# A change to a kernel

A Trainium2 kernel in raw Bass for eight cores. Each change is traced through the code before it is run; then its result is given, and at the end why.

## The inputs

From the reference program:

~~~python
kernel_name = 'mk_seq_preln_d1_jaxref_1024_f5beac'
def setup_inputs(seed: int = 0):
    np.random.seed(seed)
    _w = jnp.asarray
    def _L0_attn_setup():
        import jax, jax.numpy as jnp
        import numpy as np
        HEADS = 16
        key = jax.random.key(seed)
        k0, k1, k2, k3 = jax.random.split(key, 4)
        B, S, E, D = (4, 2048, 1024, 64)
        return {'x': jax.random.normal(k0, (B, S, E), dtype=jnp.float32), 'Wq': jax.random.normal(k1, (E, D), dtype=jnp.float32) * E ** (-0.5), 'Wk': jax.random.normal(k2, (E, D), dtype=jnp.float32) * E ** (-0.5), 'Wv': jax.random.normal(k3, (E, D), dtype=jnp.float32) * E ** (-0.5)}
    _L0_attn_in = _L0_attn_setup()
    def _L0_ffn_setup():
        import jax, jax.numpy as jnp
        import numpy as np
        DIM = 1024
        def _reference_tuple_inner(x, W_r, W_k, W_v, mu_r, mu_k):
            B, T, C = x.shape
            x_prev = jnp.concatenate([jnp.zeros((B, 1, C), x.dtype), x[:, :-1, :]], axis=1)
            xr = mu_r * x + (1.0 - mu_r) * x_prev
            xk = mu_k * x + (1.0 - mu_k) * x_prev
            r = jax.nn.sigmoid(jnp.einsum('btc,dc->btd', xr, W_r))
            k = jnp.einsum('btc,dc->btd', xk, W_k)
            k_act = jnp.square(jax.nn.relu(k))
            out = r * jnp.einsum('btc,dc->btd', k_act, W_v)
            new_state = x[:, -1, :]
            return (out, new_state)
        key = jax.random.key(seed)
        ks = jax.random.split(key, 6)
        B, T, C = (8, 2048, DIM)
        x = jax.random.normal(ks[0], (B, T, C), dtype=jnp.float32)
        s = 1.0 / np.sqrt(C)
        W_r = jax.random.uniform(ks[1], (C, C), jnp.float32, -s, s)
        W_k = jax.random.uniform(ks[2], (C, C), jnp.float32, -s, s)
        W_v = jax.random.uniform(ks[3], (C, C), jnp.float32, -s, s)
        mu_r = jax.random.uniform(ks[4], (C,), jnp.float32)
        mu_k = jax.random.uniform(ks[5], (C,), jnp.float32)
        return {'x': x, 'W_r': W_r, 'W_k': W_k, 'W_v': W_v, 'mu_r': mu_r, 'mu_k': mu_k}
    _L0_ffn_in = _L0_ffn_setup()
    _d = {
        "L0_attn_x": _L0_attn_in["x"],
        "L0_attn_Wq": _L0_attn_in["Wq"],
        "L0_attn_Wk": _L0_attn_in["Wk"],
        "L0_attn_Wv": _L0_attn_in["Wv"],
        "L0_ffn_W_r": _L0_ffn_in["W_r"],
        "L0_ffn_W_k": _L0_ffn_in["W_k"],
        "L0_ffn_W_v": _L0_ffn_in["W_v"],
        "L0_ffn_mu_r": _L0_ffn_in["mu_r"],
        "L0_ffn_mu_k": _L0_ffn_in["mu_k"],
    }
    _x0 = _d["L0_attn_x"]
    _d["L0_attn_x"] = jax.random.normal(jax.random.fold_in(jax.random.key(seed), 1), (4, 4096, 1024), dtype=_x0.dtype)
    del _x0
    return _d
~~~

## The kernel

This version passes the check below. Parts that the changes do not touch are left out, as marked.

~~~python
import numpy as np
from contextlib import ExitStack
import concourse.bass as bass
import concourse.mybir as mybir
from concourse.bass_utils import run_bass_kernel_spmd
F32 = mybir.dt.float32
BF16 = mybir.dt.bfloat16
AF = mybir.ActivationFunctionType
ALU = mybir.AluOpType
AX = mybir.AxisListType
S = 4096
C = 1024
D = 64
CT = 8
KT = 32
TT = 32
TOWN = 16
EPS = 1e-5
RC = 1.0 / C
NX = [1, 1, 1, 1, 2, 2, 4, 4, 4, 4, 4, 4]
NB = 64
T_PIECE = 30
T_TR = 25
T_MX = 40
T_EXP = {512: 77, 1024: 110}
T_FILL = {512: 25, 1024: 40}
FBLK = [1, 2, 3, 0]
LN2SEQ = [3] + list(range(4, 16)) + [0, 1, 2]
LN2OUT = list(range(16))
_PROGRAM_CACHE = {}
def t_after(i, h):
    if i % 4 == 3 and h == 2:
        return (i - 3) // 2
    if i % 4 == 1 and h == 0 and i > 5:
        return (i - 3) // 2
    return None
def unit_counts(groups):
    units = [u for g in groups for u in g]
    ends = [sum(len(g) for g in groups[:n + 1]) for n in range(len(groups))]
    after = {}
# ... lines 41 to 43 left out
    for i in range(4, TT):
        for h in range(4):
            credit += T_PIECE
            if t_after(i, h) is not None:
                credit += T_TR
            if h == 2 and i % 4 == 1 and i > 5:
# ... lines 50 to 88 left out
def build_program():
    nc = bass.Bass("TRN2", target_bir_lowering=False)
    x_in = nc.dram_tensor("x_in", [2048, C], F32, kind="ExternalInput").ap()
    xt_in = nc.dram_tensor("xt_in", [TT, 128, C], F32, kind="ExternalInput").ap()
    wqkv_in = nc.dram_tensor("wqkv_in", [128, CT * 192], F32, kind="ExternalInput").ap()
    wr_in = nc.dram_tensor("wr_in", [128, 8 * C], F32, kind="ExternalInput").ap()
    wk_in = nc.dram_tensor("wk_in", [128, 8 * C], F32, kind="ExternalInput").ap()
    wv2_in = nc.dram_tensor("wv2_in", [128, 8 * C], F32, kind="ExternalInput").ap()
    mu_in = nc.dram_tensor("mu_in", [128, 16], F32, kind="ExternalInput").ap()
    xh_in = nc.dram_tensor("xh_in", [128, 8], F32, kind="ExternalInput").ap()
    hmask_in = nc.dram_tensor("hmask_in", [128, 1], F32, kind="ExternalInput").ap()
    id_in = nc.dram_tensor("id_in", [128, 128], F32, kind="ExternalInput").ap()
    y_out = nc.dram_tensor("y_out", [2048, C], F32, kind="ExternalOutput").ap()
    groups = unit_order()
    units = [u for g in groups for u in g]
    NU = len(units)
# ... lines 105 to 111 left out
    for n, g in enumerate(groups):
        for u in g:
# ... lines 114 to 120 left out
            if u[1] == 3072:
                halo_unit[u[0]] = e_
            cnt += 2 if u[2] == 1024 else 1
            ps_after.append(cnt)
    mx_first = {}
# ... lines 126 to 134 left out
    for u in range(NU):
        if u >= NF2:
            f_of.append((u - NF2 + 2) % 3)
            f_off.append(0)
            continue
        if units[u][2] == 1024:
            bank += bank % 2
# ... lines 142 to 162 left out
    with ctx:
        identf = e(nc.sbuf_tensor("identf", [128, 128], F32))
        identb = e(nc.sbuf_tensor("identb", [128, 128], BF16))
        identc = e(nc.sbuf_tensor("identc", [128, 128], BF16))
        onesb = e(nc.sbuf_tensor("onesb", [128, 128], BF16))
        wmean = e(nc.sbuf_tensor("wmean", [128, 192], F32))
        gj = e(nc.sbuf_tensor("gj", [128, 2, 128], BF16))
        mu = e(nc.sbuf_tensor("mu", [128, 16], F32))
        hmask = e(nc.sbuf_tensor("hmask", [128, 1], F32))
        xh = e(nc.sbuf_tensor("xh", [128, 8], F32))
        onesf = e(nc.sbuf_tensor("onesf", [128, 128], F32))
        mhalf = e(nc.sbuf_tensor("mhalf", [128, 2], F32))
        dumb = e(nc.sbuf_tensor("dumb", [128, 4], F32))
        nmean = e(nc.sbuf_tensor("nmean", [128, TT], F32))
        ssq = e(nc.sbuf_tensor("ssq", [128, TT], F32))
        vpe = e(nc.sbuf_tensor("vpe", [128, TT], F32))
        rstd = e(nc.sbuf_tensor("rstd", [128, TT], F32))
        so = e(nc.sbuf_tensor("so", [128, TOWN], F32))
        sp = e(nc.sbuf_tensor("sp", [128, TOWN], F32))
        nmean2 = e(nc.sbuf_tensor("nmean2", [128, TOWN], F32))
        vpe2 = e(nc.sbuf_tensor("vpe2", [128, TOWN], F32))
        rstd2 = e(nc.sbuf_tensor("rstd2", [128, TOWN], F32))
        nmr2 = e(nc.sbuf_tensor("nmr2", [128, TOWN], F32))
        negm = e(nc.sbuf_tensor("negm", [128, KT], F32))
        ellp = e(nc.sbuf_tensor("ellp", [128, KT * 8], F32))
        ell = e(nc.sbuf_tensor("ell", [128, KT], F32))
        rell = e(nc.sbuf_tensor("rell", [128, KT], F32))
        hx = e(nc.sbuf_tensor("hx", [128, 16], F32))
        hs = e(nc.sbuf_tensor("hs", [128, 8], F32))
        hz = e(nc.sbuf_tensor("hz", [128, 8], F32))
        junkL = e(nc.sbuf_tensor("junkL", [128, 3, 1024 + KT], BF16))
        def opens(cms):
            return [cm.__enter__() for cm in cms]
        def closes(cms):
            for cm in reversed(cms):
                cm.__exit__(None, None, None)
        wc_cm = [nc.sbuf_tensor("wqkvc", [128, CT, 194], BF16)]
        wqkvc, = opens(wc_cm)
        closes(wc_cm)
        vs = e(nc.sbuf_tensor("vs", [128, KT * D], BF16))
        xf_cm = [nc.sbuf_tensor("xf", [128, TOWN, D], F32)]
        xf, = [e(cm) for cm in xf_cm]
        p0_cm = [nc.sbuf_tensor("P0", [128, 16, 2048], BF16)]
        P0, = opens(p0_cm)
        closes(p0_cm)
        w_cm = [nc.sbuf_tensor("wqkvf", [128, CT, 192], F32),
                nc.sbuf_tensor("wqkvb", [128, CT, 192], BF16)]
        wqkvf, wqkvb = opens(w_cm)
        closes(w_cm)
        x1_cm = [nc.sbuf_tensor("x1", [128, TOWN, C], F32)]
        x1, = [e(cm) for cm in x1_cm]
        r1a_cm = [nc.sbuf_tensor("xT", [128, TT, CT, 128], BF16)]
        xT, = opens(r1a_cm)
        closes(r1a_cm)
        r1b_cm = [nc.sbuf_tensor("wr", [128, 8, C], BF16),
                  nc.sbuf_tensor("wk", [128, 8, C], BF16),
                  nc.sbuf_tensor("wv2", [128, 8, C], BF16),
                  nc.sbuf_tensor("z1T", [128, 8, 1040], BF16)]
        wr, wk, wv2, z1T = [e(cm) for cm in r1b_cm]
        fold_cm = [nc.sbuf_tensor("fold", [128, 896], F32),
                   nc.sbuf_tensor("qq", [128, 4, 2, 128], BF16),
                   nc.sbuf_tensor("vt", [128, KT, D], BF16)]
        fold, qq, vt = opens(fold_cm)
        closes(fold_cm)
        r1c_cm = [nc.sbuf_tensor("xr", [128, 8, 512], BF16),
                  nc.sbuf_tensor("z1", [128, 2, C], BF16),
                  nc.sbuf_tensor("z1k", [128, C], BF16),
                  nc.sbuf_tensor("fill1", [128, 448], F32)]
        xr, z1, z1k, _f1 = [e(cm) for cm in r1c_cm]
        r2a_cm = [nc.sbuf_tensor("qk", [128, 2, S], BF16),
                  nc.sbuf_tensor("Prot", [128, 4, 2048], BF16),
                  nc.sbuf_tensor("junk", [128, 3, 1024], BF16)]
        qk, Prot, junk = opens(r2a_cm)
        closes(r2a_cm)
        qk1, qk2 = qk[:, 0, :], qk[:, 1, :]
        r2b_cm = [nc.sbuf_tensor("dxk", [128, 2, 8, 512], BF16),
                  nc.sbuf_tensor("rr", [128, 4, C], BF16),
                  nc.sbuf_tensor("ka", [128, 8, 512], BF16),
                  nc.sbuf_tensor("tmp", [128, C], F32),
                  nc.sbuf_tensor("out_tok", [128, TOWN, D], F32),
                  nc.sbuf_tensor("rl", [128, 2, 1024], BF16)]
# ... lines 244 to 246 left out
        F = [e(nc.psum_tensor(f"F{i}", [128, 1024], F32)) for i in range(2)]
        tx_cm = [nc.psum_tensor(f"tx{i}", [128, 8, 128], BF16) for i in range(2)]
        tx = opens(tx_cm)
        closes(tx_cm)
        pj_cm = [nc.psum_tensor(f"pj{i}", [128, 512], F32) for i in range(4)]
        pj = opens(pj_cm)
        closes(pj_cm)
        mt_cm = [nc.psum_tensor(f"mt{i}", [128, 2, 512], BF16) for i in range(4)]
        mt = opens(mt_cm)
        closes(mt_cm)
        F.append(e(nc.psum_tensor("F2", [128, 1024], F32)))
        tb_cm = [nc.psum_tensor(f"tb{i}", [128, 8, 128], BF16) for i in range(2)]
        tb = opens(tb_cm)
        closes(tb_cm)
        tf_cm = [nc.psum_tensor(f"tf{i}", [128, 512], F32) for i in range(2)]
        tf = opens(tf_cm)
        closes(tf_cm)
        mxp = pj[3]
        mxt = mt[3][:, :, 0:256]
        acc = e(nc.psum_tensor("acc", [128, TOWN, D], F32))
        sem = lambda name: e(nc.semaphore(name))
        D_ID = sem("D_ID")
        D_W = sem("D_W")
        D_C = sem("D_C")
        D_XT = [sem(f"D_XT{s}") for s in range(len(NX))]
        D_R = [sem(f"D_R{t}") for t in range(TOWN)]
        D_WR = sem("D_WR")
        D_WK = sem("D_WK")
        D_WV2 = sem("D_WV2")
        D_T2 = [sem(f"D_T2{i}") for i in range(2)]
        D_Y = sem("D_Y")
        V_C = sem("V_C")
        P_CS = sem("P_CS")
        V_W = sem("V_W")
        P_PR = sem("P_PR")
        V_ST = sem("V_ST")
        G_ST = sem("G_ST")
        V_E = sem("V_E")
        V_V = sem("V_V")
        P_T = sem("P_T")
        V_T = sem("V_T")
        P_MX = sem("P_MX")
        V_MX = sem("V_MX")
        P_S = sem("P_S")
        A_EXP = sem("A_EXP")
        V_VS = sem("V_VS")
        P_O = sem("P_O")
        A_TOK = sem("A_TOK")
        G_XF = sem("G_XF")
        V_X1 = sem("V_X1")
        V_ST2 = sem("V_ST2")
        R_ST2 = sem("R_ST2")
        V_NM = sem("V_NM")
        A_SD = sem("A_SD")
        A_Z1 = sem("A_Z1")
        P_T2 = sem("P_T2")
        V_T2 = sem("V_T2")
        A_T2 = sem("A_T2")
        G_C0 = sem("G_C0")
        V_D = sem("V_D")
        V_XR = sem("V_XR")
        V_XK = sem("V_XK")
        P_R = sem("P_R")
        A_SIG = sem("A_SIG")
        P_K = sem("P_K")
        A_RL = sem("A_RL")
        A_KA = sem("A_KA")
        P_F = sem("P_F")
        V_TMP = sem("V_TMP")
        V_Y = sem("V_Y")
        P_H = sem("P_H")
        V_H = sem("V_H")
        G_H = sem("G_H")
        block = e(nc.Block())
        def own_p(kt):
            return P0[:, kt, :] if kt < 16 else Prot[:, kt % 4, :]
        xt_of = [n for n, w in enumerate(NX) for _ in range(w)]
        xt_at = [sum(NX[:n]) for n in range(len(NX))]
        def vkt(kt):
            return vt[:, kt, :]
        c_blk = lambda q: 16 + 512 * (FBLK[q] % 2)
        xr_n = lambda q, j: 8 + j if q == 0 else 2 * q + 10 + j // 2
        xk_n = lambda q: 8 + q
        LN2GRP = [(3, 8), (8, 16), (0, 3)]
        ln2_grp = lambda t_: 0 if 3 <= t_ < 8 else 1 if t_ >= 8 else 2
        x1_n = lambda q, j: 2 + 4 * q + j
        NP2 = 3
        X1SEQ = [1, 0, 2, 3, 4]
        vx1_n = lambda s: (X1SEQ.index(s) if s < 5 else s) + 1
        LASTCS = [slice(0, 512), slice(512, 768), slice(768, 1024)]
        last_f = lambda cs: tf[0][:, 0:256] if cs.start == 768 else f_unit("V", 3, 3)[:, cs]
        FSEQ = []
        for q in range(4):
            FSEQ += [(kind, q, i) for kind in "RKV" for i in range(4)]
        f_at = {p: i for i, p in enumerate(FSEQ)}
        f_unit = lambda *p: F[f_at[p] % 3]
        t2_n = lambda s: 16 * ((s - NP2) // 2 + 1)
        @block.sync
        def _(sy):
            sy.dma_start(out=wqkvf[:, :, :].rearrange("p a b -> p (a b)"),
                         in_=wqkv_in).then_inc(D_W, 16)
            sy.dma_start(out=identf[:, :], in_=id_in).then_inc(D_ID, 16)
            sy.dma_start(out=mu[:, :], in_=mu_in).then_inc(D_C, 16)
            sy.dma_start(out=hmask[:, :], in_=hmask_in).then_inc(D_C, 16)
            sy.dma_start(out=xh[:, :], in_=xh_in).then_inc(D_C, 16)
            for t_ in range(TOWN):
                sy.wait_ge(P_O, out_pos[t_] + 1)
                sy.dma_start(out=x1[:, t_, :],
                             in_=x_in[t_ * 128:(t_ + 1) * 128, :]).then_inc(D_R[t_], 16)
            for s in range(NP2, 5):
                c0 = 16 + 128 * (LN2SEQ[s] % 8)
                sy.wait_ge(A_Z1, s + 1)
                sy.dma_start_transpose(out=z1T[:, :, c0:c0 + 128],
                                       in_=z1[:, s % 2, :]).then_inc(D_T2[s % 2], 16)
            for q in range(4):
                if q < 3:
                    for j in range(4):
                        s = x1_n(q + 1, j) - 1
                        t_ = LN2SEQ[s] if s < 16 else 3
                        c0 = 16 + 128 * (t_ % 8)
                        if s < 16:
                            sy.wait_ge(A_Z1, s + 1)
                        else:
                            sy.wait_ge(D_T2[s % 2], t2_n(s - 2))
                        if q >= 1:
                            sy.wait_ge(V_XK, xk_n(q - 1))
                        sy.dma_start_transpose(
                            out=z1T[:, :, c0:c0 + 128],
                            in_=z1[:, s % 2, :] if s < 16 else z1k[:, :]
                            ).then_inc(D_T2[s % 2], 16)
                for j in range(4):
                    t_ = 4 * FBLK[q] + j
                    for h, cs in enumerate(LASTCS if 4 * q + j == 15 else [slice(0, C)]):
                        sy.wait_ge(V_Y, 4 * q + j + 1 + h)
                        sy.dma_start(out=y_out[t_ * 128:(t_ + 1) * 128, cs],
                                     in_=x1[:, t_, cs]).then_inc(D_Y, 16)
            sy.wait_ge(D_Y, 16 * (TOWN + 2))
        @block.gpsimd
        def _(g):
            for n, w in enumerate(NX):
                i = xt_at[n]
                g.dma_start(out=xT[:, i:i + w, :, :].rearrange("p n a b -> p n (a b)"),
                            in_=xt_in[i:i + w].rearrange("n p c -> p n c")).then_inc(D_XT[n], 16)
            g.wait_ge(V_C, 1)
            for i in range(TT):
                g.wait_ge(V_ST, 3 * i + 3)
                g.tensor_tensor(rstd[:, i:i + 1], vpe[:, i:i + 1], mhalf[:, 0:1],
                                ALU.pow).then_inc(G_ST, 1)
            g.wait_ge(P_PR, TT)
            g.dma_start(out=wr[:, :, :].rearrange("p a b -> p (a b)"),
                        in_=wr_in).then_inc(D_WR, 16)
            for t_ in range(TOWN):
                g.wait_ge(D_R[t_], 16)
                n = 4 * t_
                g.tensor_tensor(fold[:, 0:512], x1[:, t_, 0:512], x1[:, t_, 512:1024],
                                ALU.add).then_inc(G_XF, 1)
                g.wait_ge(G_XF, n + 1)
                g.tensor_tensor(fold[:, 512:768], fold[:, 0:256], fold[:, 256:512],
                                ALU.add).then_inc(G_XF, 1)
                g.wait_ge(G_XF, n + 2)
                g.tensor_tensor(fold[:, 768:896], fold[:, 512:640], fold[:, 640:768],
                                ALU.add).then_inc(G_XF, 1)
                g.wait_ge(G_XF, n + 3)
                g.tensor_tensor(xf[:, t_, :], fold[:, 768:832], fold[:, 832:896],
                                ALU.add).then_inc(G_XF, 1)
                if t_ == 4:
                    g.dma_start(out=wk[:, :, :].rearrange("p a b -> p (a b)"),
                                in_=wk_in).then_inc(D_WK, 16)
                if t_ == 8:
                    g.dma_start(out=wv2[:, :, :].rearrange("p a b -> p (a b)"),
                                in_=wv2_in).then_inc(D_WV2, 16)
            for i in (1, 2):
                a, b = LN2GRP[i]
                g.wait_ge(V_ST2, 7 * i + 6)
                g.wait_ge(R_ST2, i)
                g.tensor_tensor(rstd2[:, a:b], vpe2[:, a:b],
                                bass.AP(mhalf, 0, [[2, 128], [0, b - a]]),
                                ALU.pow).then_inc(R_ST2, 1)
            g.wait_ge(D_T2[0], t2_n(4))
            g.wait_ge(V_XK, xk_n(0))
            g.tensor_copy(z1T[:, :, 15:16], z1T[:, :, 1039:1040]).then_inc(G_C0, 1)
            g.wait_ge(V_H, 7)
            g.tensor_tensor(hs[:, 4:5], hs[:, 3:4], mhalf[:, 0:1], ALU.pow).then_inc(G_H, 1)
        @block.vector
        def _(v):
            v.memset(mhalf[:, :], -0.5).then_inc(V_C, 1)
            v.memset(onesb[:, :], 1.0).then_inc(V_C, 1)
            v.memset(dumb[:, :], 0.0).then_inc(V_C, 1)
            v.memset(onesf[:, :], 1.0).then_inc(V_C, 1)
            v.memset(wqkvc[:, :, 192:194], 1.0).then_inc(V_W, 1)
            v.wait_ge(D_ID, 16)
            v.tensor_copy(identb[:, :], identf[:, :]).then_inc(V_C, 1)
            v.tensor_scalar(identc[:, :], identf[:, :], RC, None, ALU.mult).then_inc(V_C, 1)
            v.wait_ge(D_W, 16)
            for h in range(2):
                v.tensor_copy(wqkvb[:, 4 * h:4 * h + 4, :],
                              wqkvf[:, 4 * h:4 * h + 4, :]).then_inc(V_W, 1)
            v.wait_ge(P_CS, 1)
            v.tensor_scalar(wmean[:, :], mxp[:, 0:192], RC, None, ALU.mult).then_inc(V_W, 1)
            v.wait_ge(V_W, 4)
            for h in range(2):
                v.tensor_tensor(wqkvc[:, 4 * h:4 * h + 4, 0:192], wqkvf[:, 4 * h:4 * h + 4, :],
                                bass.AP(wmean, 0, [[192, 128], [0, 4], [1, 192]]),
                                ALU.subtract).then_inc(V_W, 1)
            def stats(i):
                b = pj[i % 3]
                v.wait_ge(P_PR, i + 1)
                v.tensor_scalar(nmean[:, i:i + 1], b[:, 192:193], -RC, None,
                                ALU.mult).then_inc(V_ST, 1)
                v.scalar_tensor_tensor(gj[:, i % 2, :], b[:, 256:384], EPS * C, identc[:, :],
                                       ALU.add, ALU.mult,
                                       accum_out=ssq[:, i:i + 1]).then_inc(V_ST, 1)
                v.wait_ge(V_ST, 3 * i + 2)
                v.scalar_tensor_tensor(vpe[:, i:i + 1], nmean[:, i:i + 1], nmean[:, i:i + 1],
                                       ssq[:, i:i + 1], ALU.mult, ALU.subtract,
                                       reverse1=True).then_inc(V_ST, 1)
            def qkv_evac(i):
                v.wait_ge(G_ST, i + 1)
                if i >= 4:
                    v.wait_ge(P_T, i // 2 - 1)
                v.tensor_scalar(qq[:, i % 4, :, :],
                                bass.AP(pj[i % 3], 0, [[512, 128], [0, 2], [1, 128]]),
                                rstd[:, i:i + 1], None, ALU.mult).then_inc(V_E, 1)
                v.tensor_scalar(vt[:, i, :], pj[i % 3][:, 128:192], rstd[:, i:i + 1], None,
                                ALU.mult).then_inc(V_V, 1)
            def t_evac(p):
                v.wait_ge(P_T, p + 1)
                v.tensor_copy(qk[:, :, 256 * p:256 * p + 256],
                              mxt[:, :, :]).then_inc(V_T, 1)
            def mx(n):
                v.wait_ge(P_MX, n + 1)
                v.reduce_max(negm[:, 4 * n:4 * n + 4],
                             mxp[:, :].rearrange("p (a b) -> p a b", b=128),
                             axis=AX.X, negate=True).then_inc(V_MX, 1)
# ... lines 481 to 499 left out
            for kt in range(KT):
# ... lines 501 to 506 left out
                v.tensor_scalar(vs[:, kt * D:(kt + 1) * D], vkt(kt),
                                rell[:, kt:kt + 1], None, ALU.mult).then_inc(V_VS, 1)
            def ln2_x1(s):
                t_ = LN2SEQ[s]
                v.wait_ge(D_R[t_], 16)
                v.wait_ge(G_XF, 4 * t_ + 4)
                v.tensor_tensor(
                    x1[:, t_, :], x1[:, t_, :],
                    bass.AP(out_tok, t_ * D, [[TOWN * D, 128], [0, 16], [1, D]]),
                    ALU.add).then_inc(V_X1, 1)
            def ln2_stats(i):
# ... lines 518 to 525 left out
                v.scalar_tensor_tensor(w, xf[:, a:b, :], 0.125, o,
                                       ALU.mult, ALU.add).then_inc(V_ST2, 1)
                v.wait_ge(V_ST2, n + 1)
                v.scalar_tensor_tensor(od, bass.AP(so, a, [[TOWN, 128], [1, b - a], [0, D]]),
                                       -1.0 / D, o, ALU.mult, ALU.add).then_inc(V_ST2, 1)
                v.wait_ge(V_ST2, n + 3)
                v.tensor_tensor(w, w, od, ALU.mult).then_inc(V_ST2, 1)
                v.wait_ge(V_ST2, n + 4)
                v.reduce_sum(sp[:, a:b], w, axis=AX.X).then_inc(V_ST2, 1)
                v.wait_ge(V_ST2, n + 5)
                v.scalar_tensor_tensor(vpe2[:, a:b], sp[:, a:b], 1.0 / D, vpe[:, a:b],
                                       ALU.mult, ALU.add).then_inc(V_ST2, 1)
                v.scalar_tensor_tensor(nmean2[:, a:b], so[:, a:b], -1.0 / D, nmean[:, a:b],
                                       ALU.mult, ALU.add).then_inc(V_ST2, 1)
            def ln2_shift(i):
                a, b = LN2GRP[i]
                if i == 0:
                    v.wait_ge(A_SD, 1)
                    v.reciprocal(rstd2[:, a:b], vpe2[:, a:b]).then_inc(R_ST2, 1)
                v.wait_ge(V_ST2, 7 * i + 7)
                v.wait_ge(R_ST2, i + 1)
                v.tensor_tensor(nmr2[:, a:b], nmean2[:, a:b], rstd2[:, a:b],
                                ALU.mult).then_inc(V_NM, 1)
            def mix_d(c0, w, o, q, n_d):
                v.tensor_tensor(dxk[:, q % 2, :, o:o + w], z1T[:, :, c0:c0 + w],
                                z1T[:, :, c0 - 1:c0 + w - 1], ALU.subtract).then_inc(V_D, 1)
                v.wait_ge(V_D, n_d)
            def mix_r(c0, w, o, q):
                for ct in range(CT):
                    ins = v.scalar_tensor_tensor(
                        xr[:, ct, o:o + w], dxk[:, q % 2, ct, o:o + w], mu[:, ct:ct + 1],
                        z1T[:, ct, c0 - 1:c0 + w - 1], ALU.mult, ALU.add)
                    if ct == CT - 1 or q == 0 and o == 0:
                        ins.then_inc(V_XR, 1)
            def mix_k(q):
                c0 = c_blk(q)
                v.wait_ge(V_XR, xr_n(q, 3))
                for ct in range(CT):
                    ins = v.scalar_tensor_tensor(
                        dxk[:, q % 2, ct, :], dxk[:, q % 2, ct, :], mu[:, 8 + ct:9 + ct],
                        z1T[:, ct, c0 - 1:c0 + 511], ALU.mult, ALU.add)
                    if ct == CT - 1 or q == 0:
                        ins.then_inc(V_XK, 1)
            def mix_half(q, h):
                c0 = c_blk(q) + 256 * h
                for s in (x1_n(q, 2 * h) - 1, x1_n(q, 2 * h + 1) - 1):
                    v.wait_ge(D_T2[s % 2], t2_n(s))
                mix_d(c0, 256, 256 * h, q, 3 + 2 * q + h)
                v.wait_ge(P_R, 4 * (q - 1) + 2 * h + 2)
                mix_r(c0, 256, 256 * h, q)
            def result(q, j):
# ... lines 577 to 581 left out
                if 4 * q + j < 15:
                    v.tensor_tensor(tmp[:, :], f_unit("V", q, j)[:, :], rr[:, j, :],
                                    ALU.mult).then_inc(V_TMP, 1)
                    v.wait_ge(V_TMP, 4 * q + j + 1)
                    v.tensor_tensor(x1[:, t_, :], x1[:, t_, :], tmp[:, :],
                                    ALU.add).then_inc(V_Y, 1)
                else:
                    for h, cs in enumerate(LASTCS):
                        v.wait_ge(P_F, 16 + h)
                        v.tensor_tensor(tmp[:, cs], last_f(cs), rr[:, j, cs],
                                        ALU.mult).then_inc(V_TMP, 1)
                        v.wait_ge(V_TMP, 16 + h)
                        v.tensor_tensor(x1[:, t_, cs], x1[:, t_, cs], tmp[:, cs],
# ... lines 595 to 623 left out
            for q in range(4):
                mix_k(q)
                if q == 1:
# ... lines 627 to 631 left out
                    v.wait_ge(V_H, 4)
                    v.tensor_scalar(hs[:, 5:7], hs[:, 0:2], RC, None,
                                    ALU.mult).then_inc(V_H, 1)
                    v.wait_ge(V_H, 5)
                    v.tensor_tensor(hs[:, 2:3], hs[:, 5:6], hs[:, 5:6],
                                    ALU.mult).then_inc(V_H, 1)
                    v.wait_ge(V_H, 6)
                    v.scalar_tensor_tensor(hs[:, 3:4], hs[:, 6:7], EPS, hs[:, 2:3],
                                           ALU.add, ALU.subtract).then_inc(V_H, 1)
                if q == 0:
                    v.wait_ge(V_H, 1)
                    v.tensor_scalar(hx[:, 0:8], xh[:, :], hs[:, 7:8], None,
                                    ALU.add).then_inc(V_H, 1)
                    v.wait_ge(V_H, 2)
                    v.tensor_tensor(hx[:, 8:16], hx[:, 0:8], hx[:, 0:8],
                                    ALU.mult).then_inc(V_H, 1)
                    v.wait_ge(A_TOK, 3)
                    ln2_stats(1)
# ... lines 650 to 659 left out
                if q == 2:
# ... lines 661 to 663 left out
                    v.tensor_scalar(hz[:, :], hx[:, 0:8], hs[:, 5:6], hs[:, 4:5],
                                    ALU.subtract, ALU.mult).then_inc(V_H, 1)
                    v.wait_ge(V_H, 8)
                    v.tensor_scalar(z1T[:, :, 15], hz[:, :], hmask[:, 0:1], None,
                                    ALU.mult).then_inc(V_H, 1)
                    v.wait_ge(V_H, 9)
                if q < 3:
# ... lines 671 to 675 left out
                    if q == 0:
                        result(q, 0)
                        result(q, 1)
                        result(q, 2)
                    mix_half(q + 1, 1)
                for j in range(0 if q else 3, 4):
                    result(q, j)
        @block.tensor
        def _(t):
            ident = identb[:, :]
            def gram(i, a=0, b=CT, first=True):
                for ct in range(a, b):
                    t.matmul(pj[i % 3][:, 256:384], xT[:, i, ct, :], xT[:, i, ct, :],
                             start=(first and ct == 0), stop=(ct == CT - 1),
                             skip_group_check=True)
            def proj(i, a=0, b=CT):
                for ct in range(a, b):
                    if i == 0 and ct % 4 == 0:
                        t.wait_ge(V_W, 5 + ct // 4)
                    ins = t.matmul(pj[i % 3][:, 0:193], xT[:, i, ct, :], wqkvc[:, ct, 0:193],
                                   start=False, stop=(ct == CT - 1), skip_group_check=True)
                if b == CT:
                    ins.then_inc(P_PR, 1)
            def PR(i, h):
                if h == 0:
                    t.wait_ge(D_XT[xt_of[i]], 16)
                    if i >= 3:
                        t.wait_ge(V_V, i - 2)
                gram(i, 2 * h, 2 * h + 2)
                proj(i, 2 * h, 2 * h + 2)
            def T(p):
                t.wait_ge(V_E, 2 * p + 2)
                if p >= 1:
                    t.wait_ge(V_T, p)
                if p >= 2 and p % 2 == 0:
                    t.wait_ge(V_MX, p // 2)
                for j in range(2):
                    i = 2 * p + j
                    o = slice(128 * j, 128 * j + 128)
                    slot = qq[:, i % 4, :, :].rearrange("p a b -> p (a b)")
                    t.transpose(mxt[:, 0, o], slot[:, 0:128], ident)
                    ins = t.transpose(mxt[:, 1, o], slot[:, 64:192], ident)
                ins.then_inc(P_T, 1)
            def MX(n):
                h = slice(64, 128)
                t.wait_ge(V_T, 2 * n + 2)
                for a in range(4):
                    kt = 4 * n + a
                    ins = t.matmul(mxp[:, a * 128:(a + 1) * 128],
                                   qk1[h, kt * 128:(kt + 1) * 128], qk2[h, 0:512:4],
                                   start=True, stop=True, skip_group_check=True,
                                   tile_position=(64, 0))
                ins.then_inc(P_MX, 1)
# ... lines 729 to 749 left out
            def out_mm(kt):
                t.wait_ge(V_VS, 3 * kt + 3)
                for i, t_ in enumerate(LN2OUT):
                    ins = t.matmul(acc[:, t_, :], own_p(kt)[:, t_ * 128:(t_ + 1) * 128],
                                   vs[:, kt * D:(kt + 1) * D],
                                   start=(kt == out_seq[0] and i % 8 == 0), stop=(kt == KT - 1),
                                   skip_group_check=True)
                    if i == 15 or kt == KT - 1 and i == 7:
                        ins.then_inc(P_O, 1)
            begun = 0
            def scores(n):
                nonlocal begun
                for _ in range(n):
                    fill(begun)
                    begun += 1
            def warm_up(n):
                for _ in range(n):
                    t.matmul(F[0][:, 0:128], onesb[:, :], onesb[:, :], start=True, stop=True,
                             skip_group_check=True)
            t.wait_ge(V_C, 2)
            warm_up(40)
            for ct in range(CT):
                if ct % 4 == 0:
                    t.wait_ge(V_W, 2 + ct // 4)
                ins = t.matmul(mxp[:, 0:192], onesb[:, :], wqkvb[:, ct, :], start=(ct == 0),
                               stop=(ct == CT - 1), skip_group_check=True)
            ins.then_inc(P_CS, 1)
            warm_up(12)
            t.wait_ge(D_XT[0], 16)
            gram(0)
            t.wait_ge(D_XT[1], 16)
            gram(1)
            proj(0)
            proj(1)
            t.wait_ge(V_C, 5)
            for i in range(2, 4):
                for h in range(4):
                    PR(i, h)
                    if t_after(i, h) is not None:
                        T(t_after(i, h))
            warm_up(12)
            T(1)
            warm_up(6)
            MX(0)
            for i in range(4, TT):
                for h in range(4):
                    PR(i, h)
                    if t_after(i, h) is not None:
                        T(t_after(i, h))
                    if h == 2 and i % 4 == 1 and i > 5:
                        MX((i - 5) // 4)
                    scores(n_after[i, h])
            T(15)
            scores(1)
            MX(7)
            scores(NB - begun)
            t.wait_ge(V_MX, 8)
            for u_ in range(NB, NU):
# ... lines 808 to 823 left out
            def T2(s, n, to):
                t.wait_ge(A_Z1, n)
                for ct in range(CT):
                    src = (z1k[:, ct * 128:(ct + 1) * 128] if s == 0
                           else z1[:, s % 2, ct * 128:(ct + 1) * 128])
                    ins = t.transpose(to[:, ct, :], src, ident)
                ins.then_inc(P_T2, 1)
            def f_free(*p):
                if f_at[p] >= 3:
                    kind, q, i = FSEQ[f_at[p] - 3]
                    if kind == "R":
                        t.wait_ge(A_SIG, 4 * q + i + 1)
                    elif kind == "K":
                        t.wait_ge(A_RL, 4 * q + i + 1)
                    else:
                        t.wait_ge(V_TMP, 4 * q + i + 1)
            def R(q, j):
                if q == 0 and j == 0:
                    t.wait_ge(D_WR, 16)
                    t.wait_ge(V_H, 1)
                else:
                    t.wait_ge(V_XR, xr_n(q, j))
                f_free("R", q, j)
                f = f_unit("R", q, j)
                for ct in range(CT):
                    if q == 0 and j == 0:
                        t.wait_ge(V_XR, ct + 1)
                    for hh in range(2):
                        ins = t.matmul(f[:, hh * 512:(hh + 1) * 512],
                                       xr[:, ct, j * 128:(j + 1) * 128],
                                       wr[:, ct, hh * 512:(hh + 1) * 512],
                                       start=(ct == 0), stop=(ct == CT - 1),
                                       skip_group_check=True)
                ins.then_inc(P_R, 1)
            def K(q, k_):
                if q == 0 and k_ == 0:
                    t.wait_ge(D_WK, 16)
                else:
                    t.wait_ge(V_XK, xk_n(q) if q else 8)
                f_free("K", q, k_)
                f = f_unit("K", q, k_)
                for dd in range(2):
                    dt = 2 * k_ + dd
                    for ct in range(CT):
                        if q == 0 and k_ == 0 and dd == 0:
                            t.wait_ge(V_XK, ct + 1)
                        ins = t.matmul(f[:, dd * 512:(dd + 1) * 512],
                                       wk[:, ct, dt * 128:(dt + 1) * 128],
                                       dxk[:, q % 2, ct, :],
                                       start=(ct == 0), stop=(ct == CT - 1),
                                       skip_group_check=True)
                ins.then_inc(P_K, 1)
            def V(q, j):
# ... lines 877 to 880 left out
                if 4 * q + j == 15:
                    for cs in LASTCS:
                        for dt in range(CT):
                            ins = t.matmul(last_f(cs), ka[:, dt, j * 128:(j + 1) * 128],
                                           wv2[:, dt, cs],
                                           start=(dt == 0),
                                           stop=(dt == CT - 1), skip_group_check=True)
                        ins.then_inc(P_F, 1)
                    return
                for i in range(16):
# ... lines 891 to 893 left out
                    ins = t.matmul(f[:, hh * 512:(hh + 1) * 512],
                                   ka[:, dt, j * 128:(j + 1) * 128],
                                   wv2[:, dt, hh * 512:(hh + 1) * 512],
                                   start=(dt == 0), stop=(dt == CT - 1),
                                   skip_group_check=True)
                ins.then_inc(P_F, 1)
            def warm(n):
                for i in range(n):
                    t.matmul(F[1][:, 0:512], ident, qk2[:, 0:512], start=True, stop=True,
                             skip_group_check=True)
            warm(11)
            T2(1, 1, tx[1])
            warm(1)
            T2(0, 2, tx[0])
            warm(2)
            t.wait_ge(A_TOK, 3)
            T2(2, 3, tb[0])
            warm(1)
            for q in range(4):
                for j in range(4):
                    R(q, j)
                for k_ in range(4):
                    K(q, k_)
                for j in range(4):
                    V(q, j)
                if q == 0:
                    t.wait_ge(V_C, 2)
                    t.wait_ge(V_H, 3)
                    t.matmul(tf[1][:, 0:16], onesf[:, :], hx[:, :], start=True, stop=True,
                             skip_group_check=True).then_inc(P_H, 1)
        @block.scalar
        def _(sc):
            sc.wait_ge(V_C, 3)
            sc.activation(dumb[:, 1:2], dumb[:, 0:1], AF.Exp)
            def exps(u_):
                kt, i0, w = units[u_]
                if u_ in mx_first:
                    sc.wait_ge(V_MX, mx_first[u_])
                if i0 == 0 and kt >= 20:
                    sc.wait_ge(P_O, out_pos[kt - 4] + 1)
                if i0 < 2048:
                    dst = own_p(kt)[:, i0:i0 + w]
                elif i0 == 2048:
                    dst = junk[:, u_ % 3, :]
                else:
                    dst = junkL[:, u_ % 3, 31 - kt:31 - kt + 1024]
                sc.wait_ge(P_S, ps_after[u_])
                sc.activation(dst, F[f_of[u_]][:, f_off[u_]:f_off[u_] + w], AF.Exp, bias=negm[:, kt:kt + 1],
                              accum_out=ellp[:, ell_col[u_]:ell_col[u_] + 1]
                              ).then_inc(A_EXP, 1)
            for u_ in range(NU):
                exps(u_)
            sc.activation(dumb[:, 2:3], dumb[:, 0:1], AF.Sqrt)
            sc.wait_ge(P_O, KT)
            sc.activation(out_tok[:, 3:8, :], acc[:, 3:8, :], AF.Copy).then_inc(A_TOK, 1)
            sc.wait_ge(P_O, KT + 1)
            sc.activation(out_tok[:, 8:16, :], acc[:, 8:16, :], AF.Copy).then_inc(A_TOK, 1)
            sc.activation(out_tok[:, 0:3, :], acc[:, 0:3, :], AF.Copy).then_inc(A_TOK, 1)
            def ln2_apply(s):
                t_ = LN2SEQ[s]
# ... lines 954 to 959 left out
                elif s > 4:
                    sc.wait_ge(D_T2[s % 2], t2_n(s - 2))
                sc.activation(z1k[:, :] if s == 0 else z1[:, s % 2, :], x1[:, t_, :],
                              AF.Identity,
                              bias=nmr2[:, t_:t_ + 1],
                              scale=rstd2[:, t_:t_ + 1]).then_inc(A_Z1, 1)
            def sig(q, j):
                sc.wait_ge(P_R, 4 * q + j + 1)
                if q >= 1:
                    sc.wait_ge(V_TMP, 4 * (q - 1) + j + 1)
                sc.activation(rr[:, j, :], f_unit("R", q, j)[:, :], AF.Sigmoid).then_inc(A_SIG, 1)
            def relu_sq(q, k_):
                sc.wait_ge(P_K, 4 * q + k_ + 1)
                sc.activation(rl[:, k_ % 2, :], f_unit("K", q, k_)[:, :], AF.Relu).then_inc(A_RL, 1)
                if q >= 1 and k_ == 0:
                    sc.wait_ge(P_F, 4 * q)
                sc.wait_ge(A_RL, 4 * q + k_ + 1)
                sc.activation(ka[:, 2 * k_:2 * k_ + 2, :].rearrange("p a b -> p (a b)"),
                              rl[:, k_ % 2, :], AF.Square).then_inc(A_KA, 1)
# ... lines 979 to 983 left out
            sc.activation(z1T[:, :, c_blk(0):c_blk(0) + 128], tx[1][:, :, :],
                          AF.Copy).then_inc(A_T2, 1)
            ln2_apply(2)
            ln2_apply(3)
            sc.wait_ge(P_T2, 3)
            sc.activation(z1T[:, :, c_blk(0) + 128:c_blk(0) + 256], tb[0][:, :, :],
                          AF.Copy).then_inc(A_T2, 1)
            ln2_apply(4)
            sc.activation(dumb[:, 3:4], dumb[:, 0:1], AF.Sigmoid)
            for q in range(4):
                for j in range(4):
                    sig(q, j)
                nx = [x1_n(q + 1, j) - 1 for j in range(4)] if q < 3 else []
                if q == 0:
                    relu_sq(q, 0)
# ... lines 999 to 1004 left out
                    ln2_apply(nx[3])
                    continue
                if nx:
                    ln2_apply(nx[0])
# ... lines 1009 to 1019 left out
def kernel(L0_attn_x, L0_attn_Wq, L0_attn_Wk, L0_attn_Wv,
# ... lines 1021 to 1030 left out
    def rows(w):
        n = w.shape[1]
        return np.ascontiguousarray(w.reshape(8, 128, n).transpose(1, 0, 2).reshape(128, 8 * n))
# ... lines 1034 to 1042 left out
    for c in range(8):
# ... lines 1044 to 1047 left out
        xt = np.ascontiguousarray(
            xp.reshape(TT, 128, CT, 128).transpose(0, 3, 2, 1)).reshape(TT, 128, C)
        in_maps.append({
            "x_in": np.ascontiguousarray(own), "xt_in": xt,
            "wqkv_in": wqkv,
            "wr_in": wr, "wk_in": wk, "wv2_in": wv2,
# ... lines 1054 to 1065 left out
~~~

## The check

Each version is built for the chip and then run in the instruction-level simulator with its race detector on. The run must end, and the outputs must be finite and agree with the reference within bounds. A version can fail by a data race, a semaphore race, a deadlock, NaN or inf, wrong values, a read of memory that it has not written, or a refusal by the build. The simulator fills memory that was never written with NaN and refuses most reads of bytes that still belong to an earlier tile.

## Change 1, to the kernel above

~~~diff
--- before.py
+++ after.py
@@ -206,8 +206,9 @@
         P0, = opens(p0_cm)
         closes(p0_cm)
         w_cm = [nc.sbuf_tensor("wqkvf", [128, CT, 192], F32),
-                nc.sbuf_tensor("wqkvb", [128, CT, 192], BF16)]
-        wqkvf, wqkvb = opens(w_cm)
+                nc.sbuf_tensor("wqkvb", [128, CT, 192], BF16),
+                nc.sbuf_tensor("x0f", [128, 4, C], F32)]
+        wqkvf, wqkvb, x0f = opens(w_cm)
         closes(w_cm)
         x1_cm = [nc.sbuf_tensor("x1", [128, TOWN, C], F32)]
         x1, = [e(cm) for cm in x1_cm]
@@ -275,6 +276,7 @@
         D_WV2 = sem("D_WV2")
         D_T2 = [sem(f"D_T2{i}") for i in range(2)]
         D_Y = sem("D_Y")
+        A_CX = sem("A_CX")
         V_C = sem("V_C")
         P_CS = sem("P_CS")
         V_W = sem("V_W")
@@ -345,7 +347,11 @@
         def _(sy):
             sy.dma_start(out=wqkvf[:, :, :].rearrange("p a b -> p (a b)"),
                          in_=wqkv_in).then_inc(D_W, 16)
+            for i in range(2):
+                sy.dma_start(out=x0f[:, i, :], in_=xt_in[i]).then_inc(D_XT[i], 16)
             sy.dma_start(out=identf[:, :], in_=id_in).then_inc(D_ID, 16)
+            for i in range(2, 4):
+                sy.dma_start(out=x0f[:, i, :], in_=xt_in[i]).then_inc(D_XT[i], 16)
             sy.dma_start(out=mu[:, :], in_=mu_in).then_inc(D_C, 16)
             sy.dma_start(out=hmask[:, :], in_=hmask_in).then_inc(D_C, 16)
             sy.dma_start(out=xh[:, :], in_=xh_in).then_inc(D_C, 16)
@@ -383,7 +389,10 @@
             sy.wait_ge(D_Y, 16 * (TOWN + 2))
         @block.gpsimd
         def _(g):
+            g.wait_ge(D_W, 16)
             for n, w in enumerate(NX):
+                if n < 4:
+                    continue
                 i = xt_at[n]
                 g.dma_start(out=xT[:, i:i + w, :, :].rearrange("p n a b -> p n (a b)"),
                             in_=xt_in[i:i + w].rearrange("n p c -> p n c")).then_inc(D_XT[n], 16)
@@ -434,9 +443,6 @@
             v.memset(dumb[:, :], 0.0).then_inc(V_C, 1)
             v.memset(onesf[:, :], 1.0).then_inc(V_C, 1)
             v.memset(wqkvc[:, :, 192:194], 1.0).then_inc(V_W, 1)
-            v.wait_ge(D_ID, 16)
-            v.tensor_copy(identb[:, :], identf[:, :]).then_inc(V_C, 1)
-            v.tensor_scalar(identc[:, :], identf[:, :], RC, None, ALU.mult).then_inc(V_C, 1)
             v.wait_ge(D_W, 16)
             for h in range(2):
                 v.tensor_copy(wqkvb[:, 4 * h:4 * h + 4, :],
@@ -448,8 +454,13 @@
                 v.tensor_tensor(wqkvc[:, 4 * h:4 * h + 4, 0:192], wqkvf[:, 4 * h:4 * h + 4, :],
                                 bass.AP(wmean, 0, [[192, 128], [0, 4], [1, 192]]),
                                 ALU.subtract).then_inc(V_W, 1)
+            v.wait_ge(D_ID, 16)
+            v.tensor_copy(identb[:, :], identf[:, :]).then_inc(V_C, 1)
+            v.tensor_scalar(identc[:, :], identf[:, :], RC, None, ALU.mult).then_inc(V_C, 1)
             def stats(i):
                 b = pj[i % 3]
+                if i == 0:
+                    v.wait_ge(V_C, 6)
                 v.wait_ge(P_PR, i + 1)
                 v.tensor_scalar(nmean[:, i:i + 1], b[:, 192:193], -RC, None,
                                 ALU.mult).then_inc(V_ST, 1)
@@ -698,7 +709,10 @@
                     ins.then_inc(P_PR, 1)
             def PR(i, h):
                 if h == 0:
-                    t.wait_ge(D_XT[xt_of[i]], 16)
+                    if i < 4:
+                        t.wait_ge(A_CX, i + 1)
+                    else:
+                        t.wait_ge(D_XT[xt_of[i]], 16)
                     if i >= 3:
                         t.wait_ge(V_V, i - 2)
                 gram(i, 2 * h, 2 * h + 2)
@@ -775,11 +789,11 @@
                                stop=(ct == CT - 1), skip_group_check=True)
             ins.then_inc(P_CS, 1)
             warm_up(12)
-            t.wait_ge(D_XT[0], 16)
+            t.wait_ge(A_CX, 1)
             gram(0)
-            t.wait_ge(D_XT[1], 16)
+            proj(0)
+            t.wait_ge(A_CX, 2)
             gram(1)
-            proj(0)
             proj(1)
             t.wait_ge(V_C, 5)
             for i in range(2, 4):
@@ -925,6 +939,10 @@
         def _(sc):
             sc.wait_ge(V_C, 3)
             sc.activation(dumb[:, 1:2], dumb[:, 0:1], AF.Exp)
+            for i in range(4):
+                sc.wait_ge(D_XT[i], 16)
+                sc.activation(xT[:, i, :, :].rearrange("p a b -> p (a b)"), x0f[:, i, :],
+                              AF.Copy).then_inc(A_CX, 1)
             def exps(u_):
                 kt, i0, w = units[u_]
                 if u_ in mx_first:
~~~

### Trace

1. The hunks, in order.
   - Allocation: `x0f` [128,4,1024] F32 joins `w_cm` beside `wqkvf` and `wqkvb`.
   - Semaphore `A_CX` is new.
   - Sync queue: four loads `xt_in[0..3]` into `x0f`, raising `D_XT[0..3]`.
   - Gpsimd: a wait on `D_W`, and loads n = 0..3 are skipped.
   - Vector: the `identb`/`identc` block moves below the `wqkvc` subtractions; `stats(0)` gains `v.wait_ge(V_C, 6)`.
   - `PR`: i < 4 waits on `A_CX` in place of `D_XT`.
   - Tensor prologue: `A_CX` waits, and the order is now gram(0), proj(0), gram(1), proj(1).
   - Scalar: four Copy activations from `x0f` into `xT[:, 0..3]`, each raising `A_CX`.

2. Space. Is there room for 16,384 more bytes per partition? `w_cm` is opened at the address that `P0` had and closed before `x1` opens at that same address. Its sizes are `wqkvf` 8*192*4 = 6144, `wqkvb` 3072 and `x0f` 16384, 25600 in total. `x1` and `P0` are each 65536 there. The group lies inside both, so the peak does not grow and `xT`, allocated above `x1`, shares no bytes with it.

3. Aliases of `x0f`. It occupies bytes 9216 to 25600 of the region, which are `P0` rows kt 2 to 6 (4096 bytes each) and also `x1` tiles 2 to 6. Can an exp overwrite `x0f` before its Copy has read it? The Copies precede `exps` on the scalar queue. The first exps also wait on `P_S`, raised by score matmuls. In the tensor program no scores are issued before the i = 4 loop, behind `PR(3,0)`, which waits `A_CX` ≥ 4. All four Copies have therefore completed before the PE passes that point, and the exps wait on matmuls issued later. The fill body is not printed, but its place in the queue is. The write after read is thus ordered by semaphores, not only by queue position.

4. The `x1` loads from sync wait `P_O`, which follows the exps and the output matmuls. They are later still. The loads into `x0f` themselves have nothing earlier in those bytes: `P0` is first written by exps, and `wqkvf`/`wqkvb` are disjoint neighbours.

5. The new DMAs. `x0f[:, i, :]` is [128,1024] F32 and `xt_in[i]` is [128,1024] F32. The old gpsimd load converted F32 to BF16, and the Trainium skill ties a cast in a DMA to the gpsimd queue. Would sync now be asked to cast? No: both sides are F32, and the conversion is done by the activation. Layout: the old destination flattened `xT[:, i]` as "(a b)"; the Copy's output flattens "p a b -> p (a b)" the same way, so element order is kept.

6. `D_XT` counts. `NX` begins 1,1,1,1, so `xt_of[i]` = i for i < 4 and `xt_at[4]` = 4. Each of `D_XT[0..3]` receives exactly one increment of 16, from sync, since gpsimd executes `continue` for n < 4. Gpsimd loads start at n = 4, covering i = 4,5, and the last, n = 11, covers 28..31. Every `xT` slot has one writer. With one DMA per semaphore, a wait of 16 means that all of its data landed.

7. Readers of `xT` slots 0 to 3. gram(0) waits `A_CX` ≥ 1, gram(1) waits ≥ 2, `PR(2,0)` waits 3 and `PR(3,0)` waits 4; h = 1..3 follow on the same queue. The Copies raise `A_CX` to 1,2,3,4 on completion, in strict queue order. For `PR(4,0)` the wait is `D_XT[4]`. No slot is read unwritten.

8. Legality of the Copy: ScalarE reads SBUF F32 and writes SBUF BF16, 128 partitions by 1024. `dumb` precedes it with Exp; Copy is one of the functions present in every table set, so no wrong table follows.

9. `V_C` after the move. Increments are `mhalf` 1, `onesb` 2, `dumb` 3, `onesf` 4, then `identb` 5 and `identc` 6; all come from the vector engine and in that order, as before. Is `V_C` 5 still `identb`? Yes, and the tensor queue waits 5 before any `T`. The scalar wait of 3 and the gpsimd wait of 1 still mean memsets. `identc` is first read in `stats(0)`, which now waits `V_C` ≥ 6, so the same-engine read after write has a semaphore. Later tiles follow that wait.

10. The removed order on vector: the old `D_ID` wait came before the `D_W` wait. `wqkvb`, `wmean` and `wqkvc` use no identity, so nothing lost its guard. `V_W` still counts memset 1, copies 2 and 3, `wmean` 4, subtractions 5 and 6, and proj(0) waits 5 and 6.

11. Deadlock, run by hand. The sync loads have no wait in front. Vector waits `D_W`, makes `wqkvb`, and waits `P_CS`. The PE raises `P_CS` after `V_W` 2 and 3, before any `A_CX` wait. Vector then finishes `wqkvc`, waits `D_ID`, and goes on. Scalar needs `V_C` 3 and `D_XT`. The PE then gets `A_CX` 1, `V_W` 5 and 6, `A_CX` 2, and `V_C` 5. Gpsimd needs `D_W`, then `V_ST`, raised after `P_PR`. No arrow points back.

12. PSUM under the new order. gram(0) uses `pj[0]` columns 256:384 with start at ct = 0, clearing that bank's bits; proj(0) writes 0:193 without start, overwriting first and then accumulating. gram(1) and proj(1) use `pj[1]`, another bank. Can vector's `stats(0)` collide with gram(1)? It reads `pj[0]` after `P_PR` 1, while the PE writes `pj[1]` and `pj[2]`; `PR(3,0)`, back on `pj[0]`, waits `V_V` ≥ 1. `P_PR` still counts tile 0 first.

13. Values: the BF16 tiles now come from a ScalarE Copy rather than from a casting DMA, with the same source numbers. At most a rounding detail could differ. `fill`, `kernel`, `ln2_apply`, `ln2_stats`, `result`, `unit_counts` and `unit_order` are partly left out; the diff alters none of their printed lines.

14. Weighing. No fault was found. The riskiest new access is the Copy's read of `x0f[:, 3, :]` under the bytes of `P0`; `t.wait_ge(A_CX, i + 1)` in `PR(3,0)`, ahead of every score, closes it. The second is `identc` after its move, closed by `v.wait_ge(V_C, 6)`. The forecast is a pass.

Verdict before the run: it passes the check (chance of passing: 93 in 100).

### Result

The version passed the check. It also gave the right result on a Trainium2 chip.

## Why change 1 passed

A near version failed with a data race:

~~~text
RaceCondition: Single-core race (core 0)
READ(identc) without proper synchronization with prior op WRITE(identc) which is DVE instruction #12, but this READ is only synchronized with DVE instructions through #10.
Prior Instruction I-396 : DVE TensorScalarPtr out=[dt.bfloat16@identc_set:[[128, 128], [1, 128]]] in=[dt.float32@identf_set:[[128, 128], [1, 128]], 0.0009765625] op0=AluOpType.mult reverse0=False op1=AluOpType.bypass reverse1=False apply_transpose=False is_tensor_scalar_addr=False is_scalar_tensor_tensor=False is_tensor_tensor_scan=False negate_second_output=False  update:S[V_C]++1
[cut]
~~~

From that version to this one:

~~~diff
--- before.py
+++ after.py
@@ -460,4 +460,6 @@
             def stats(i):
                 b = pj[i % 3]
+                if i == 0:
+                    v.wait_ge(V_C, 6)
                 v.wait_ge(P_PR, i + 1)
                 v.tensor_scalar(nmean[:, i:i + 1], b[:, 192:193], -RC, None,
~~~

The weak place is `identc`. Change 1 moves its write below the `wqkvc` subtractions, making it the twelfth vector instruction: five memsets, two `wqkvb` copies, `wmean`, two subtractions, `identb`, `identc`.

`stats(0)` reads it on the same engine. Its wait on `P_PR` 1 comes from `proj(0)`, which waited on `V_W` 6, the second subtraction, instruction 10. The near version's message says exactly this: the read is "only synchronized with DVE instructions through #10", while the write is "DVE instruction #12". The line `v.wait_ge(V_C, 6)` in `stats` waits for the increment that `identc` itself raises.

Before the change, `identc` came before `wmean`, whose increment `v.wait_ge(V_W, 4)` awaited, so in queue order that wait covered it.

The deciding rule is the Trainium skill's on VectorE: the drain between operations does not make a same-engine read after write safe; a semaphore does. The message applies the same rule.

The other new risk, `x0f` under `P0`, is closed by `t.wait_ge(A_CX, i + 1)` in `PR(3,0)`, ahead of every score and so of every exp.

The trace in hindsight. The forecast was right. Step 9 decided it: `identc` is first read in `stats(0)`, behind `V_C` ≥ 6. Step 3 closed the `x0f` overlap correctly.

Step 10 is false where it concludes "so nothing lost its guard". `identc` lost the cover of `v.wait_ge(V_W, 4)`, which it had while written before `wmean`; the added `V_C` 6 wait, which step 9 credits, replaces it.

Step 13 left a possible rounding difference open. The check passed and the chip's result was right, so any such difference stayed within the bounds for these inputs. Step 3 named the unprinted fill body but rested on its printed call position.

To carry over. When a VectorE write is moved later past waits on its own queue, find which earlier wait had covered its same-engine reader and check that some wait, on that write's own increment or a later VectorE instruction's, or an explicit drain still covers that write.
